# LayerNorm-2 transpose stage of the output-projection stream regrouped from four-tile chunks to two-tile pairs, with two staging buffers for the transposed activations

A Trainium2 kernel in raw Bass for eight cores, reviewed for correctness before it was run.

## The reference

~~~python
import numpy as np
import jax
import jax.numpy as jnp
def _softmax(x, axis=-1):
    return jax.nn.softmax(x, axis=axis)
def _gelu(x):
    return jax.nn.gelu(x, approximate=True)
def _silu(x):
    return jax.nn.silu(x)
def _sigmoid(x):
    return jax.nn.sigmoid(x)
def _layernorm(x, axis=-1, eps=1e-5):
    m = jnp.mean(x, axis=axis, keepdims=True)
    v = jnp.var(x, axis=axis, keepdims=True)
    return (x - m) / jnp.sqrt(v + eps)
def _scatter_add(tgt, idx, src, axis=0):
    return tgt.at[idx].add(src)
def _segment_sum(src, seg, n):
    return jax.ops.segment_sum(src, seg, n)
kernel_name = 'mk_adaln_d1_jaxref_1024_bcaef6'
def setup_inputs(seed: int = 0):
    np.random.seed(seed)
    _w = jnp.asarray
    def _L0_attn_setup():
        import jax, jax.numpy as jnp
        import numpy as np
        B, S, H = (8, 1024, 1024)
        HEADS = 8
        HD = H // HEADS
        LAMBDA_INIT = 0.8
        LN_EPS = 1e-05
        key = jax.random.key(seed)
        ks = jax.random.split(key, 16)
        xavier = float(np.sqrt(6.0 / (H + H)))
        inp = {'hidden_states': jax.random.normal(ks[0], (B, S, H), dtype=jnp.float32), 'Wq': jax.random.uniform(ks[1], (H, H), jnp.float32, -xavier, xavier), 'bq': jnp.zeros((H,), jnp.float32), 'Wk': jax.random.uniform(ks[2], (H, H), jnp.float32, -xavier, xavier), 'bk': jnp.zeros((H,), jnp.float32), 'Wv': jax.random.uniform(ks[3], (H, H), jnp.float32, -xavier, xavier), 'bv': jnp.zeros((H,), jnp.float32), 'Wo': jax.random.uniform(ks[4], (H, H), jnp.float32, -xavier, xavier), 'bo': jnp.zeros((H,), jnp.float32), 'lambda_q1': 0.02 * jax.random.normal(ks[5], (HD,), jnp.float32), 'lambda_k1': 0.02 * jax.random.normal(ks[6], (HD,), jnp.float32), 'lambda_q2': 0.02 * jax.random.normal(ks[7], (HD,), jnp.float32), 'lambda_k2': 0.02 * jax.random.normal(ks[8], (HD,), jnp.float32), 'ln_w': jnp.ones((H,), jnp.float32), 'ln_b': jnp.zeros((H,), jnp.float32)}
        return inp
    _L0_attn_in = _L0_attn_setup()
    def _L0_ffn_setup():
        import jax, jax.numpy as jnp
        import numpy as np
        N_EMBD = 1024
        N_STATE = 4096
        key = jax.random.key(seed)
        k_x, k_w1, k_b1, k_w2, k_b2 = jax.random.split(key, 5)
        x = jax.random.normal(k_x, (4, 2048, N_EMBD), dtype=jnp.float32)
        w1 = jax.random.normal(k_w1, (N_EMBD, N_STATE), dtype=jnp.float32) * (1.0 / np.sqrt(N_EMBD))
        b1 = jax.random.normal(k_b1, (N_STATE,), dtype=jnp.float32) * 0.02
        w2 = jax.random.normal(k_w2, (N_STATE, N_EMBD), dtype=jnp.float32) * (1.0 / np.sqrt(N_STATE))
        b2 = jax.random.normal(k_b2, (N_EMBD,), dtype=jnp.float32) * 0.02
        return {'x': x, 'w1': w1, 'b1': b1, 'w2': w2, 'b2': b2}
    _L0_ffn_in = _L0_ffn_setup()
    _L0_c = _w((lambda *s: np.random.randn(*s).astype(np.float32) * 0.05)(8, 1024))
    _L0_wmod = _w((lambda *s: np.random.randn(*s).astype(np.float32) * 0.05)(1024, 6 * 1024) * (1024 ** -0.5))
    _d = {
        "L0_attn_hidden_states": _L0_attn_in["hidden_states"],
        "L0_attn_Wq": _L0_attn_in["Wq"],
        "L0_attn_bq": _L0_attn_in["bq"],
        "L0_attn_Wk": _L0_attn_in["Wk"],
        "L0_attn_bk": _L0_attn_in["bk"],
        "L0_attn_Wv": _L0_attn_in["Wv"],
        "L0_attn_bv": _L0_attn_in["bv"],
        "L0_attn_Wo": _L0_attn_in["Wo"],
        "L0_attn_bo": _L0_attn_in["bo"],
        "L0_attn_lambda_q1": _L0_attn_in["lambda_q1"],
        "L0_attn_lambda_k1": _L0_attn_in["lambda_k1"],
        "L0_attn_lambda_q2": _L0_attn_in["lambda_q2"],
        "L0_attn_lambda_k2": _L0_attn_in["lambda_k2"],
        "L0_attn_ln_w": _L0_attn_in["ln_w"],
        "L0_attn_ln_b": _L0_attn_in["ln_b"],
        "L0_ffn_w1": _L0_ffn_in["w1"],
        "L0_ffn_b1": _L0_ffn_in["b1"],
        "L0_ffn_w2": _L0_ffn_in["w2"],
        "L0_ffn_b2": _L0_ffn_in["b2"],
        "L0_c": _L0_c,
        "L0_wmod": _L0_wmod,
    }
    _x0 = _d["L0_attn_hidden_states"]
    _d["L0_attn_hidden_states"] = jax.random.normal(jax.random.fold_in(jax.random.key(seed), 1), (8, 4096, 1024), dtype=_x0.dtype)
    del _x0
    return _d
def reference(L0_attn_hidden_states, L0_attn_Wq, L0_attn_bq, L0_attn_Wk, L0_attn_bk, L0_attn_Wv, L0_attn_bv, L0_attn_Wo, L0_attn_bo, L0_attn_lambda_q1, L0_attn_lambda_k1, L0_attn_lambda_q2, L0_attn_lambda_k2, L0_attn_ln_w, L0_attn_ln_b, L0_ffn_w1, L0_ffn_b1, L0_ffn_w2, L0_ffn_b2, L0_c, L0_wmod):
    def _L0_attn_ref(hidden_states, Wq, bq, Wk, bk, Wv, bv, Wo, bo, lambda_q1, lambda_k1, lambda_q2, lambda_k2, ln_w, ln_b):
        import jax, jax.numpy as jnp
        import numpy as np
        B, S, H = (8, 1024, 1024)
        HEADS = 8
        HD = H // HEADS
        LAMBDA_INIT = 0.8
        LN_EPS = 1e-05
        b, s, h = hidden_states.shape
        q = hidden_states @ Wq + bq
        k = hidden_states @ Wk + bk
        v = hidden_states @ Wv + bv
        q = q.reshape(b, s, HEADS, HD).transpose(0, 2, 1, 3)
        k = k.reshape(b, s, HEADS, HD).transpose(0, 2, 1, 3)
        v = v.reshape(b, s, HEADS, HD).transpose(0, 2, 1, 3)
        scores = jnp.einsum('bhqd,bhkd->bhqk', q, k) / jnp.sqrt(jnp.float32(HD))
        attn = jax.nn.softmax(scores, axis=-1)
        half = HEADS // 2
        v1 = jnp.concatenate([v[:, :half], v[:, :half]], axis=1)
        v2 = jnp.concatenate([v[:, half:], v[:, half:]], axis=1)
        out1 = jnp.einsum('bhqk,bhkd->bhqd', attn, v1)
        out2 = jnp.einsum('bhqk,bhkd->bhqd', attn, v2)
        lam1 = jnp.exp(jnp.sum(lambda_q1 * lambda_k1))
        lam2 = jnp.exp(jnp.sum(lambda_q2 * lambda_k2))
        lam = lam1 - lam2 + LAMBDA_INIT
        attn_out = out1 - lam * out2
        attn_out = attn_out.transpose(0, 2, 1, 3).reshape(b, s, h)
        mu = jnp.mean(attn_out, axis=-1, keepdims=True)
        var = jnp.var(attn_out, axis=-1, keepdims=True)
        normed = (attn_out - mu) / jnp.sqrt(var + LN_EPS) * ln_w + ln_b
        attn_out = (1.0 - LAMBDA_INIT) * normed
        return attn_out @ Wo + bo
    def _L0_ffn_ref(x, w1, b1, w2, b2):
        import jax, jax.numpy as jnp
        import numpy as np
        N_EMBD = 1024
        N_STATE = 4096
        h = jax.nn.gelu(jnp.einsum('bse,eh->bsh', x, w1) + b1, approximate=False)
        return jnp.einsum('bsh,he->bse', h, w2) + b2
    x = L0_attn_hidden_states
    mod = (_silu(L0_c) @ L0_wmod).reshape(L0_c.shape[0], 6, 1, -1)
    sa, ca, ga, sb, cb, gb = (mod[:, 0], mod[:, 1], mod[:, 2], mod[:, 3], mod[:, 4], mod[:, 5])
    ga = (2 * (ga >= 0) - 1) * jnp.maximum(jnp.abs(ga), 0.25)
    gb = (2 * (gb >= 0) - 1) * jnp.maximum(jnp.abs(gb), 0.25)
    h = _layernorm(x, axis=-1) * (1 + ca) + sa
    x = x + ga * _L0_attn_ref(h, L0_attn_Wq, L0_attn_bq, L0_attn_Wk, L0_attn_bk, L0_attn_Wv, L0_attn_bv, L0_attn_Wo, L0_attn_bo, L0_attn_lambda_q1, L0_attn_lambda_k1, L0_attn_lambda_q2, L0_attn_lambda_k2, L0_attn_ln_w, L0_attn_ln_b)
    h = _layernorm(x, axis=-1) * (1 + cb) + sb
    x = x + gb * _L0_ffn_ref(h, L0_ffn_w1, L0_ffn_b1, L0_ffn_w2, L0_ffn_b2)
    return x
~~~

## The kernel before

This version failed with a data race:

~~~text
RaceCondition: Single-core race (core 0)
WRITE(h2_1_142) without proper synchronization with prior op READ(h2_1_142) which is PE instruction #12932, but this WRITE is only synchronized with PE instructions through #12914.
Prior Instruction I-15913 :  PE Matmult out=[dt.bfloat16@sc1_set+1152:[[2048, 128], [1, 128]]] in=[dt.bfloat16@ident_b_78_set:[[128, 128], [1, 128]], dt.bfloat16@h2_1_142_set+256:[[1024, 128], [1, 128]]] start_tensor_calc=True stop_tensor_calc=True is_transpose=True tile_size=(128, 128) tile_position=(0, 0) 
Current Instruction I-25467 : DVE TensorScalarPtr out=[dt.bfloat16@h2_1_142_set:[[1024, 128], [1, 1024]]] in=[dt.float32@xo0_131_set:[[1024, 128], [1, 1024]], dt.float32@mvC1_114_set:[[2, 128], [1, 1]], dt.float32@rsC1_118_set:[[1, 128], [1, 1]]] op0=AluOpType.subtract reverse0=False op1=AluOpType.mult reverse1=False apply_transpose=False is_tensor_scalar_addr=False is_scalar_tensor_tensor=False is_tensor_tensor_scan=False negate_second_output=False  update:S[dve]++1
~~~

Parts that the change does not touch are left out, as marked.

~~~python
import numpy as np
from contextlib import ExitStack
import concourse.bass as bass
import concourse.mybir as mybir
from concourse.bass_utils import run_bass_kernel_spmd
F32 = mybir.dt.float32
BF16 = mybir.dt.bfloat16
AF = mybir.ActivationFunctionType
ALU = mybir.AluOpType
AXX = mybir.AxisListType.X
B, S, H, HEADS, HD, FF = 8, 4096, 1024, 8, 128, 4096
NT = S // 128
KT = H // 128
MT = FF // 128
CW = 512
NC = S // CW
QCW = 1024
NQC = S // QCW
EPS = 1e-5
ISQ = float(1.0 / np.sqrt(HD))
LAMBDA_INIT = 0.8
OUT_SCALE = 1.0 - LAMBDA_INIT
NEG_HALF_LN_HD = float(-0.5 * np.log(HD))
R0 = 16512
RV = R0 + 65536
RW = RV + 33024
SL = [RW + 32768, RW + 49152, RW + 65536]
EX = SL[2] + 16384
AO = EX + 6144
SQ = AO + 4096
STG = SQ + 2048
CN = STG + 16384
ENGINES = ("tensor", "scalar", "vector", "gpsimd", "sync")
SIGNAL = {"tensor": "pe", "scalar": "act", "vector": "dve", "gpsimd": "pl"}
class Prog:
    def __init__(self):
        self.streams = {e: [] for e in ENGINES}
        self.counts = {}
    def _put(self, eng, build, waits, sem, by):
        w = [t for t in waits if t is not None]
        self.streams[eng].append((build, w, sem, by))
# ... lines 42 to 44 left out
        return (sem, self.counts[sem])
    def op(self, eng, build, waits=(), sig=True):
        return self._put(eng, build, waits, SIGNAL[eng] if sig else None, 1)
    def dma(self, eng, dst, src, sem, waits=()):
        return self._put(eng, lambda e: e.dma_start(dst, src), waits, sem, 16)
    def last(self, sem):
        return (sem, self.counts[sem])
    def realize(self, block, sems):
        def section(eng):
            def body(e):
                seen = {}
                for build, waits, sem, by in self.streams[eng]:
                    for s, v in waits:
                        if seen.get(s, 0) < v:
# ... lines 59 to 69 left out
def build_nc():
    nc = bass.Bass("TRN2", target_bir_lowering=False)
    def din(name, shape):
        return nc.dram_tensor(name, shape, F32, kind="ExternalInput").ap()
# ... lines 74 to 82 left out
    out_d = nc.dram_tensor("out", [S, H], F32, kind="ExternalOutput").ap()
    ao_scr = nc.dram_tensor("ao_scr", [S, H], BF16, kind="Internal").ap()
    x1_scr = nc.dram_tensor("x1_scr", [S, H], F32, kind="Internal").ap()
    g_scr = nc.dram_tensor("g_scr", [2, H], F32, kind="Internal").ap()
    h2T_scr = nc.dram_tensor("h2T_scr", [NC, 128, KT * CW], BF16, kind="Internal").ap()
# ... lines 88 to 129 left out
    rec8 = const("rec8", 8, F32)
    nmx = [const("nmx%d" % i, NC, F32) for i in range(2)]
    bnd = [const("bnd%d" % i, 4, F32) for i in range(2)]
    bst = const("bst", 8 * 6, F32)
# ... lines 134 to 143 left out
    sc = [root.enter_context(nc.psum_tensor("sc%d" % i, [128, 1024], F32)) for i in range(2)]
    bk = [root.enter_context(nc.psum_tensor("bk%d" % i, [128, 512], F32)) for i in range(4)]
    def bank(i):
        if i < 4:
            return sc[i // 2][:, (i % 2) * 512:(i % 2 + 1) * 512]
        return bk[i - 4][:, :]
    def bank_bf(i):
        return bank(i).bitcast(BF16)
    free = [None] * 8
    def mm(out, lhsT, rhs, start, stop, waits=(), sig=False):
        return p.op("tensor", lambda e: e.matmul(out, lhsT, rhs, start=start, stop=stop,
                                                 skip_group_check=True), waits, sig)
    def tr(out, in_, waits=(), sig=False):
        return p.op("tensor", lambda e: e.transpose(out, in_, ident_b[:, :]), waits, sig)
    def act(out, in_, fn, waits=(), sig=True, bias=0.0, scale=1.0):
        return p.op("scalar", lambda e: e.activation(out, in_, fn, bias=bias, scale=scale),
                    waits, sig)
    def tt(out, a, b, op, waits=(), sig=True, eng="vector"):
        return p.op(eng, lambda e: e.tensor_tensor(out, a, b, op), waits, sig)
    def ts(out, a, s1, s2, op0, op1=None, waits=(), sig=True, eng="vector"):
        if op1 is None:
            return p.op(eng, lambda e: e.tensor_scalar(out, a, s1, None, op0), waits, sig)
        return p.op(eng, lambda e: e.tensor_scalar(out, a, s1, s2, op0, op1), waits, sig)
    def stt(out, a, s, b, op0, op1, waits=(), sig=True):
        return p.op("vector", lambda e: e.scalar_tensor_tensor(out, a, s, b, op0, op1),
                    waits, sig)
    def cp(out, a, waits=(), sig=True, eng="vector"):
        return p.op(eng, lambda e: e.tensor_copy(out, a), waits, sig)
    def memset(out, val, waits=(), sig=False, eng="gpsimd"):
        return p.op(eng, lambda e: e.memset(out, val), waits, sig)
    p.op("gpsimd", lambda e: e.iota(iota_t[:, :], pattern=[[-1, 128]], base=0,
                                    channel_multiplier=1,
# ... lines 176 to 184 left out
    for j in range(4):
        k_wm1.append(p.dma(
            "gpsimd", wm1v[:, :, j * 512:(j + 1) * 512],
            wmod_d[:, j * 512:(j + 1) * 512].rearrange("(k p) n -> p k n", p=128),
# ... lines 189 to 192 left out
    Wkd = Wk_d[:, :].rearrange("(k p) n -> p k n", p=128)
    p.dma("gpsimd", Wkv[:, :, 0:256], Wkd[:, :, 0:256], "wa")
    k_wa = p.dma("gpsimd", Wqv[:, :, 0:256], Wqd[:, :, 0:256], "wa")
    p.dma("gpsimd", Wkv[:, :, 256:H], Wkd[:, :, 256:H], "wb")
    k_wb = p.dma("gpsimd", Wqv[:, :, 256:H], Wqd[:, :, 256:H], "wb")
    for off, n, d in ((C_C, 8, c_d), (C_BQ, 8, bq_d), (C_BK, 8, bk_d), (C_LNW, 8, lnw_d),
                      (C_LNB, 8, lnb_d), (C_B1, 32, b1_d)):
        p.dma("sync", rows[off:off + n, :], d[:].rearrange("(k p) -> k p", p=128), "vec")
    for i, d in enumerate((lq1_d, lk1_d, lq2_d, lk2_d)):
        p.dma("sync", rows[C_L + i:C_L + i + 1, :], d[None, :], "vec")
    k_rows = p.last("vec")
    k_bv = p.dma("scalar", bvbc[:, :], bv_d[:].partition_broadcast(128), "bv")
    x_tok = {}
    norm_tok = {}
    def x_load(c):
        for i in range(4):
            t = 4 * c + i
            x_tok[t] = p.dma("sync", xr[i][:, :], x_d[t * 128:(t + 1) * 128, :], "x%d" % i,
                             [norm_tok.get(t - 4)])
    x_load(0)
    wvv = wv_st[:, :].rearrange("p (k n) -> p k n", k=KT)
# ... lines 214 to 226 left out
    free[7] = k_lam
    k_bveff = stt(bveff[:, :], bvbc[:, CW:H], lamneg[:, 0:1], bvbc[:, 0:CW],
                  ALU.mult, ALU.add, [k_lam, k_bv])
    for j in range(16):
        for kt in range(KT):
            k = mm(bank(6)[:, j:j + 1], wm1[:, kt * 2048 + j * 128:kt * 2048 + (j + 1) * 128],
                   silu_T[:, kt:kt + 1], kt == 0, kt == KT - 1,
                   [k_silu, k_wm1[j // 4]] if kt == 0 else (), sig=(j == 15 and kt == KT - 1))
    k_wm1_used = k
    stat_tok = {}
    def stats1(c):
        mv = mvA[c % 2]
        for i in range(4):
            k1 = p.op("vector", lambda e, i=i: e.bn_stats(
                bst[:, 12 * i:12 * i + 6], xr[i][:, 0:512]), [x_tok[4 * c + i]])
            k2 = p.op("vector", lambda e, i=i: e.bn_stats(
                bst[:, 12 * i + 6:12 * i + 12], xr[i][:, 512:1024]))
            k3 = p.op("vector", lambda e, i=i: e.bn_aggr(
                mv[:, 2 * i:2 * i + 2], bst[:, 12 * i:12 * i + 12]), [k2])
        mvv = mv[:, :].rearrange("p (i s) -> p i s", s=2)
        k4 = act(rsA[c % 2][:, :], mvv[:, :, 1], AF.Ln, [k3, k_const], bias=eps_c[:, 0:1])
        k5 = act(rsA[c % 2][:, :], rsA[c % 2][:, :], AF.Exp, [k4], scale=-0.5)
        k6 = stt(nmA[c % 2][:, :], mvv[:, :, 0], -1.0, rsA[c % 2][:, :], ALU.mult, ALU.mult, [k5])
        stat_tok[c] = (k5, k6)
    T_pe = {}
    def norm1(c):
        k5, k6 = stat_tok[c]
        for i in range(4):
            t = 4 * c + i
            w = [k5, k6, T_pe.get(c - 1)]
            if i < 2:
                norm_tok[t] = ts(h_bf[i][:, :], xr[i][:, :], mvA[c % 2][:, 2 * i:2 * i + 1],
# ... lines 259 to 264 left out
    def transpose1(c):
        for kp in range(4):
            b = kp % 2
            for k2 in range(2):
                kt = 2 * kp + k2
                for i in range(4):
                    k = tr(bank_bf(b)[:, k2 * 512 + i * 128:k2 * 512 + (i + 1) * 128],
                           h_bf[i][:, kt * 128:(kt + 1) * 128],
                           [free[b], norm_tok[4 * c + i]] if kt % 2 == 0 else (),
                           sig=(k2 == 1 and i == 3))
            T_pe[c] = k
            for k2 in range(2):
                kt = 2 * kp + k2
                dst = hT[:, kt * S + c * CW:kt * S + (c + 1) * CW]
                src = bank_bf(b)[:, k2 * 512:(k2 + 1) * 512]
                if b == 0:
                    f = ts(dst, src, caT[:, kt:kt + 1], saT[:, kt:kt + 1], ALU.mult, ALU.add,
                           [k, k_mod1[0]])
                else:
                    f = act(dst, src, AF.Identity, [k, k_mod1[0]],
                            bias=saT[:, kt:kt + 1], scale=caT[:, kt:kt + 1])
            free[b] = f
# ... lines 287 to 290 left out
    def vproj(c):
        for i in range(4):
            t = 4 * c + i
            b = 2 + i % 2
            for kt in range(KT):
                k = mm(bank(b), hT[:, kt * S + t * 128:kt * S + (t + 1) * 128],
                       Wvc[:, kt * CW:(kt + 1) * CW], kt == 0, kt == KT - 1,
                       [free[b], hT_tok[(c, 0)], hT_tok[(c, 1)], k_wvc[0]] if kt == 0 else (),
                       sig=kt == KT - 1)
# ... lines 300 to 305 left out
    def proj_mm(b, W, h, c, kt, waits=()):
        return mm(bank(b), W[:, kt * H + h * 128:kt * H + (h + 1) * 128],
                  hT[:, kt * S + c * CW:kt * S + (c + 1) * CW], kt == 0, kt == KT - 1,
                  waits, sig=kt == KT - 1)
    kq_tok = {}
    sq_free = [None, None]
    nrm_in = {}
    def qkproj(c):
        n = 0
        for h in range(2):
            for w, (W, dst, col) in enumerate(((Wk_sb, kS[h], C_BK), (Wq_sb, qS[h], C_BQ))):
                b = 4 + n % 2
                for kt in range(KT):
                    k = proj_mm(b, W, h, c, kt, [free[b], k_wa, hT_tok[(c, 0)], hT_tok[(c, 1)]]
                                if kt == 0 else ())
                free[b] = act(dst[:, c * CW:(c + 1) * CW], bank(b), AF.Identity,
                              [k, k_wm1_used], bias=vecT[:, col + h:col + h + 1])
                kq_tok[h] = free[b]
                nrm_in[(c, h, w)] = (dst, free[b])
                n += 1
    def norm_mm(b, sq, w, waits):
        return mm(bank(b)[64 * w:64 * w + 64, :], ones64[:, :], sq[:, :], True, True,
                  waits, sig=True)
    def norms1(c):
        for h in range(2):
            for w in range(2):
                dst, ev = nrm_in[(c, h, w)]
                src = dst[:, c * CW:(c + 1) * CW]
                ks = tt(sqA[w][:, :], src, src, ALU.mult, [ev, sq_free[w]], eng="gpsimd")
                sq_free[w] = k = norm_mm(6 + h, sqA[w], w, [ks, free[6 + h]])
            free[6 + h] = p.op("vector", lambda e, h=h: e.reduce_max(
# ... lines 337 to 355 left out
    norm1(0)
    p.dma("scalar", wvv[:, 0:4, :], Wvd[:, 0:4, :], "wv0", [k_wm1[1]])
    p.dma("scalar", wvv[:, 4:8, :], Wvd[:, 4:8, :], "wv1", [k_wm1[1]])
    x_load(1)
    stats1(1)
# ... lines 361 to 363 left out
    for kt in range(KT):
        k_wvc[0] = stt(Wvc[:, kt * CW:(kt + 1) * CW], wvv[:, kt, CW:H], lamneg[:, 0:1],
                       wvv[:, kt, 0:CW], ALU.mult, ALU.add,
                       [p.last("wv0"), k_lam] if kt == 0 else [p.last("wv1")] if kt == 4 else ())
    k_ones[0] = memset(v_aug[:, :].rearrange("p (t c) -> p t c", c=129)[:, :, 128:129], 1.0,
                       [k_wvc[0]], sig=True)
    norm1(1)
    for c in range(NC):
        vproj(c)
        if c >= 1:
            norms1(c - 1)
        if c + 1 < NC:
            transpose1(c + 1)
        qkproj(c)
        if c + 2 < NC:
            x_load(c + 2)
            stats1(c + 2)
            norm1(c + 2)
    norms1(NC - 1)
    for h in range(2):
        for _ in bound(h, 6 + h):
            pass
    def proj_fill(h, between):
        b = 7
        ks, qs, r = kS[h % 3], qS[h % 3], h % 2
        for c in range(NC):
            cs = slice(c * CW, (c + 1) * CW)
            for w, (W, dst, col) in enumerate(((Wk_sb, ks, C_BK), (Wq_sb, qs, C_BQ))):
                kt = 0
                for n in (2, 1, 1, 2, 1, 1):
# ... lines 394 to 396 left out
                    yield
                free[b] = ts(dst[:, cs], bank(b), vecT[:, col + h:col + h + 1], None, ALU.add,
                             waits=[k])
                kq_tok[h] = free[b]
                tt(sqF[w][:, :], dst[:, cs], dst[:, cs], ALU.mult, [free[b], sq_free[w]])
                yield
                yield
# ... lines 404 to 411 left out
    AVJ = [(0, 0), (0, 129), (0, 258), (1, 0), (1, 129), (1, 258), (2, 0), (2, 129)]
    NG = HEADS * NQC * NT
# ... lines 414 to 416 left out
    def emit_qk(g):
        h, qc = order[g // NT]
        kt = g % NT
        s = g % 2
        w = [kq_tok[h], exp_tok.get(g - 2)]
        if g < 2:
            w += [free[2 * s], free[2 * s + 1]]
# ... lines 424 to 427 left out
        exp_tok[g] = act(expT[g % 3][:, :], sc[s][:, :], AF.Exp,
                         [k, bneg_tok[h], av_pe.get(g - 3)], bias=Bneg[:, h:h + 1], scale=ISQ)
    def emit_av(g):
        h, qc = order[g // NT]
        kt = g % NT
        for j in range(8):
            b, off = AVJ[j]
            first = kt == 0 and off == 0
            last = kt == NT - 1 and j in (2, 5, 7)
            k = mm(bk[b][:, off:off + 129], expT[g % 3][:, j * 128:(j + 1) * 128],
                   v_aug[:, kt * 516 + (h % 4) * 129:kt * 516 + (h % 4 + 1) * 129],
                   first, kt == NT - 1,
                   ([exp_tok[g], v_tok[NT - 1], k_ones[0]] if j == 0 else [])
                   + ([free[4 + b]] if first else []),
                   sig=last or j == 7)
            if last:
                av_last[b] = k
        av_pe[g] = k
        if kt < NT - 1:
            return
        m = g // NT
        for b in range(3):
            n = 3 if b < 2 else 2
# ... lines 451 to 453 left out
            free[4 + b] = tt(
                ao_ch[m % 2][:, b * 384:b * 384 + n * 128].rearrange("p (j c) -> p j c", c=128),
                v[:, :, 0:128],
                rec8[:, 3 * b:3 * b + n].unsqueeze(2).to_broadcast([128, n, 128]),
                ALU.mult, [k, ao_tok.get(m - 2)])
        ao_tok[m] = p.dma(
            "sync", ao_scr[qc * QCW:(qc + 1) * QCW, h * 128:(h + 1) * 128]
            .rearrange("(j p) d -> p j d", p=128),
            ao_ch[m % 2][:, :].rearrange("p (j d) -> p j d", j=8), "ao%d" % (m % 2),
# ... lines 463 to 466 left out
    g_tok = {}
    sc_tok = [None]
    k_sr = [None]
    def mod2(j):
        b = 7
        col = (3 * H, 4 * H, 2 * H, 5 * H)[j // 2] + (j % 2) * 512
        if j == 0:
            k_sr[0] = cp(silu_r[:, :].rearrange("p (k n) -> p k n", k=KT),
                         silu_T[:, :].unsqueeze(2).to_broadcast([128, KT, 128]),
                         [k_silu, p.last("pe")])
        kw = p.dma("gpsimd", wms[:, :].rearrange("p (k n) -> p k n", k=KT),
                   wmod_d[:, col:col + 512].rearrange("(k p) n -> p k n", p=128), "wm0",
                   [p.last("pe")])
        for _ in range(12):
            yield
        if j < 4:
# ... lines 483 to 492 left out
            else:
                sc_tok[0] = free[b] = ts(cbT[:, 4 * j - 8:4 * j - 4], bank(b)[:, 0:4], 1.0, None,
                                         ALU.add, waits=[k])
            yield
            return
        for kt in range(KT):
# ... lines 499 to 501 left out
            yield
        old = g_tok.get(j - 1)
        k0 = ts(tg[0][:, :], bank(b), 0.0, 2.0, ALU.is_ge, ALU.mult, [k, old])
        k1 = free[b] = cp(tg[1][:, :], bank(b))
        k2 = stt(tg[2][:, :], tg[1][:, :], -1.0, tg[1][:, :], ALU.mult, ALU.max, [k1])
        yield
        k3 = ts(tg[2][:, :], tg[2][:, :], 0.25, None, ALU.max, waits=[k2])
        k4 = stt(tg[0][:, :], tg[0][:, :], -1.0, tg[2][:, :], ALU.add, ALU.mult, [k0, k3])
        g_tok[j] = p.dma("sync", g_scr[j // 2 - 2:j // 2 - 1, (j % 2) * 512:(j % 2 + 1) * 512],
                         tg[0][0:1, :], "gs%d" % (j % 2), [k4])
        yield
    Wo_sb = at("Wo_sb", KT * H, BF16, RW)
    ln_r = [at("ln_r%d" % i, KT * 128, BF16, STG + 8192 + 2048 * i) for i in range(2)]
    ga_b = at("ga_b", H, F32, STG)
    gabo = at("gabo", H, F32, STG + 4096)
    wo_tok = {}
    def wo_prep():
        b = 7
        done = p.last("pe")
        kd = p.last("dve")
        k_wo = p.dma("gpsimd", Wo_sb[:, :].rearrange("p (k n) -> p k n", k=KT),
                     Wo_d[:, :].rearrange("(k p) n -> p k n", p=128), "wo", [done])
        k_ga = p.dma("sync", ga_b[:, :], g_scr[0, :].partition_broadcast(128), "ga",
                     [done, kd, g_tok[4], g_tok[5]])
        k_bo = p.dma("sync", gabo[:, :], bo_d[:].partition_broadcast(128), "bo", [done, kd])
        for i, (col, f) in enumerate(((C_LNB, OUT_SCALE), (C_LNW, 2.0 ** -10))):
            kr = ts(ln_r[i][:, :].rearrange("p (k n) -> p k n", k=KT),
                    vecT[:, col:col + 8].unsqueeze(2).to_broadcast([128, KT, 128]), f, None,
                    ALU.mult, waits=[done, g_tok[6], g_tok[7]])
        for _ in range(22):
            yield
        for ch in range(2):
            cs = slice(ch * 512, (ch + 1) * 512)
            for i in range(2):
                for kt in range(KT):
                    k = mm(bank(b), ln_r[i][:, kt * 128:(kt + 1) * 128],
                           Wo_sb[:, kt * H + ch * 512:kt * H + (ch + 1) * 512],
                           kt == 0, kt == KT - 1, [free[b], kr, k_wo] if kt == 0 else (),
                           sig=kt == KT - 1)
                    if kt % 2 == 1:
                        yield
                if i == 0:
                    k1 = free[b] = tt(gabo[:, cs], bank(b), gabo[:, cs], ALU.add, [k, k_bo])
                    k2 = tt(gabo[:, cs], gabo[:, cs], ga_b[:, cs], ALU.mult, [k1, k_ga])
                    wo_tok["ga"] = ts(ga_b[:, cs], ga_b[:, cs], OUT_SCALE, None, ALU.mult,
                                      waits=[k2])
                    yield
                else:
                    for kt in range(KT):
                        w = Wo_sb[:, kt * H + ch * 512:kt * H + (ch + 1) * 512]
                        free[b] = stt(w, w, vecT[:, C_LNW + kt:C_LNW + kt + 1], bank(b),
                                      ALU.mult, ALU.subtract, [k])
                        if kt % 2 == 1:
                            yield
                    wo_tok["w"] = free[b]
    xo = [at("xo%d" % i, H, F32, RW + 16384 + 4096 * i) for i in range(3)]
    tmp = [at("tmp%d" % i, 512, F32, RW + 28672 + 2048 * i) for i in range(2)]
    aoR = [at("aoR%d" % i, H, BF16, SL[2] + 2048 * i) for i in range(2)]
    aoT = [at("aoT%d" % i, H, BF16, SL[2] + 4096 + 2048 * i) for i in range(2)]
    h2T = at("h2T", KT * CW, BF16, SL[2] + 8192)
    h2 = [at("h2_%d" % i, H, BF16, STG + 8192 + 2048 * i) for i in range(4)]
    xg_tok, rs_tok, aoT_tok, Ta_pe, wo_pe, x1_tok, st_tok, h2_tok, Th_pe, h2T_tok = (
        {} for _ in range(10))
    tmp_tok = [None, None]
    ln2_tok = {}
    aos_tok = {}
    def rstd(mv, rs, k, t):
        k = ts(rs[:, :], mv[:, 1:2], EPS, None, ALU.add, waits=[k], eng="gpsimd")
        return tt(rs[:, :], rs[:, :], nh_c[:, :], ALU.pow, [k], eng="gpsimd")
    def o_front(t):
        i, s = t % 2, t % 3
        kx = p.dma("sync", xo[s][:, :], x_d[t * 128:(t + 1) * 128, :], "xo%d" % s,
                   [st_tok.get(t - 3), ln2_tok.get(t - 3), wo_tok["w"]])
        ka = p.dma("sync", aoR[i][:, :], ao_scr[t * 128:(t + 1) * 128, :], "ar%d" % i,
                   [ao_tok[8 * 3 + 2 * (t // 8)], ao_tok[8 * 3 + 2 * (t // 8) + 1],
                    Ta_pe.get(t - 2), aos_tok.get(t - 2), wo_tok["w"]])
        xg_tok[t] = tt(xo[s][:, :], xo[s][:, :], gabo[:, :], ALU.add, [kx, wo_tok["ga"]],
                       eng="gpsimd")
        o = 24 * (t % 2)
        for hf in range(2):
            k = p.op("vector", lambda e, hf=hf: e.bn_stats(
                bst[:, o + 6 * hf:o + 6 * hf + 6], aoR[i][:, hf * 512:(hf + 1) * 512]), [ka])
        aos_tok[t] = k
        k = p.op("vector", lambda e: e.bn_aggr(mvB[t % 4][:, :], bst[:, o:o + 12]), [k])
        rs_tok[t] = rstd(mvB[t % 4], rsB[t % 4], k, t)
        Ta_pe[t] = ka
    def o_Ta(t, b, eng):
        i = t % 2
        for kt in range(KT):
            k = tr(bank_bf(b)[:, kt * 128:(kt + 1) * 128], aoR[i][:, kt * 128:(kt + 1) * 128],
                   [free[b], Ta_pe[t]] if kt == 0 else (), sig=kt == KT - 1)
        Ta_pe[t] = k
        if eng == "vector":
            free[b] = cp(aoT[i][:, :], bank_bf(b), [k, wo_pe.get(t - 2)])
        else:
            free[b] = act(aoT[i][:, :], bank_bf(b), AF.Copy, [k, wo_pe.get(t - 2)])
        aoT_tok[t] = free[b]
    def o_mm(t, ch, b, kts):
        for kt in kts:
            k = mm(bank(b), aoT[t % 2][:, kt * 128:(kt + 1) * 128],
                   Wo_sb[:, kt * H + ch * 512:kt * H + (ch + 1) * 512], kt == 0, kt == KT - 1,
                   [free[b], aoT_tok[t], wo_tok["w"]] if kt == 0 else (), sig=kt == KT - 1)
        wo_pe[t] = k
        return k
    def o_evac(t, ch, b, k):
        cs = slice(ch * 512, (ch + 1) * 512)
        s = t % 3
        free[b] = stt(tmp[ch][:, :], bank(b), rsB[t % 4][:, 0:1], ga_b[:, cs],
                      ALU.mult, ALU.mult, [k, rs_tok[t], tmp_tok[ch], wo_tok["ga"]])
        tmp_tok[ch] = x1_tok[(t, ch)] = tt(xo[s][:, cs], xo[s][:, cs], tmp[ch][:, :], ALU.add,
                                           [free[b], xg_tok[t]], eng="gpsimd")
    def o_ln2(t, eng):
        s = t % 3
        st_tok[t] = p.dma("sync", x1_scr[t * 128:(t + 1) * 128, :], xo[s][:, :], "xs%d" % s,
                          [x1_tok[(t, 0)], x1_tok[(t, 1)]])
        o = 24 * (t % 2) + 12
        for hf in range(2):
            k = p.op("vector", lambda e, hf=hf: e.bn_stats(
                bst[:, o + 6 * hf:o + 6 * hf + 6], xo[s][:, hf * 512:(hf + 1) * 512]),
                [x1_tok[(t, hf)]])
        k = p.op("vector", lambda e: e.bn_aggr(mvC[t % 4][:, :], bst[:, o:o + 12]), [k])
        ln2_tok[t] = rstd(mvC[t % 4], rsC[t % 4], k, t)
    def o_norm2(t):
        ln2_tok[t] = h2_tok[t] = ts(h2[t % 4][:, :], xo[t % 3][:, :], mvC[t % 4][:, 0:1],
                                    rsC[t % 4][:, 0:1], ALU.subtract, ALU.mult,
                                    [ln2_tok[t], Th_pe.get(t // 4 - 1), wo_tok["w"]])
    def o_Th(c, kp, b, eng):
        for k2 in range(2):
            kt = 2 * kp + k2
            for i in range(4):
                k = tr(bank_bf(b)[:, k2 * 512 + i * 128:k2 * 512 + (i + 1) * 128],
                       h2[i][:, kt * 128:(kt + 1) * 128],
                       [free[b], h2_tok[4 * c + i]] if k2 == 0 else (), sig=k2 == 1 and i == 3)
        Th_pe[c] = k
        for k2 in range(2):
            kt = 2 * kp + k2
            dst, src = h2T[:, kt * CW:(kt + 1) * CW], bank_bf(b)[:, k2 * 512:(k2 + 1) * 512]
            w = [k, sc_tok[0], h2T_tok.get(c - 1)]
            if eng == "vector":
                free[b] = ts(dst, src, cbT[:, kt:kt + 1], sbT[:, kt:kt + 1], ALU.mult, ALU.add, w)
            else:
                free[b] = act(dst, src, AF.Identity, w, bias=sbT[:, kt:kt + 1],
                              scale=cbT[:, kt:kt + 1])
        if kp == 3:
            h2T_tok[c] = p.dma("sync", h2T_scr[c, :, :], h2T[:, :], "ht", [free[b]])
    def o_stream(t0, t1, banks, engs, end):
        nb = [0]
        def nxt():
            nb[0] += 1
            return banks[nb[0] % len(banks)]
        def ready(t):
            return t >= NT or (8 * 3 + 2 * (t // 8) + 1) in ao_tok
        if t0 == 0:
            while not ready(0):
                yield
            o_front(0)
            o_front(1)
            for _ in range(14):
                yield
            o_Ta(0, nxt(), engs[0])
            yield
        for t in range(t0, t1):
            b = nxt()
            o_mm(t, 0, b, (0, 1, 2))
            yield
            o_mm(t, 0, b, (3, 4, 5))
            yield
            o_evac(t, 0, b, o_mm(t, 0, b, (6, 7)))
            if t >= 1:
                o_norm2(t - 1)
            yield
            if t + 1 < NT:
                while not ready(t + 1):
                    yield
                o_Ta(t + 1, nxt(), engs[0])
            yield
            b = nxt()
            o_mm(t, 1, b, (0, 1, 2))
            yield
            o_mm(t, 1, b, (3, 4, 5))
            yield
            o_evac(t, 1, b, o_mm(t, 1, b, (6, 7)))
            if t + 2 < NT:
                while not ready(t + 2):
                    yield
                o_front(t + 2)
            o_ln2(t, engs[1])
            yield
            if t >= 5 and t % 4 != 0 or t >= 8:
                pass
            if t >= 5:
                c, kp = (t - 5) // 4, (t - 5) % 4
                o_Th(c, kp, nxt(), engs[2])
            yield
        if end:
            o_norm2(NT - 1)
            for q in range(NT - 5, NT):
                o_Th(q // 4, q % 4, nxt(), engs[2])
                yield
    w1_sb = at("w1_sb", KT * FF, BF16, R0)
    k_w1 = []
    def load_w1():
        done = p.last("pe")
        for q in range(4):
            k_w1.append(p.dma(
                "gpsimd", w1_sb[:, :].rearrange("p (k f) -> p k f", k=KT)[:, :, q * 1024:(q + 1) * 1024],
                w1_d[:, :].rearrange("(k p) f -> p k f", p=128)[:, :, q * 1024:(q + 1) * 1024],
                "w1%d" % q, [done]))
    T_ATT = 22
    def head67():
        yield from bound(7, 7)
        yield from wo_prep()
        load_w1()
        yield from o_stream(0, T_ATT, [7], ("vector", "vector", "vector"), False)
    def head_fill(h):
        if h >= 1:
            yield from bound(h + 1, 7)
        yield from proj_fill(h + 2, {3: mod2(2 * h), 7: mod2(2 * h + 1)} if h < 4 else {})
    fill = None
    for g in range(NG + 2):
        seg = g // (NQC * NT)
        if g < NG:
            emit_qk(g)
            if g % (NQC * NT) == 0 and seg <= 6:
                if fill is not None:
                    for _ in fill:
                        pass
                fill = head_fill(seg) if seg < 6 else head67()
        n = 6 if g % NT == 2 else 1
        if seg < 4 and g % 4 == 3:
            n += 1
        for _ in range(n):
            next(fill, None)
        if g >= 2:
            emit_av(g - 2)
    for i in range(4):
        free[i] = exp_tok[NG - 2 + i // 2]
    k_att = p.last("pe")
    for _ in fill:
        pass
    EX_end = exp_tok[NG - 1]
    w2c = [at("w2c%d" % i, H, BF16, RV + 2048 * i if i < 16 else SL[0] + 2048 * (i - 16))
           for i in range(MT)]
    k_w2 = []
    w2lo = at("w2lo", 16 * H, BF16, RV)
    w2hi = at("w2hi", 16 * H, BF16, SL[0])
    for q in range(4):
        half, o = (w2lo, w2hi)[q // 2], (q % 2) * 8
        k_w2.append(p.dma(
            "gpsimd", half[:, :].rearrange("p (k n) -> p k n", k=16)[:, o:o + 8, :],
            w2_d[:, :].rearrange("(k p) n -> p k n", p=128)[:, 8 * q:8 * q + 8, :],
            "w2%d" % q, [k_att]))
    h2F = [at("h2F0", KT * CW, BF16, EX), h2T]
    k_h2F = {}
    def load_h2(b, waits):
        k_h2F[b] = p.dma("scalar" if b == 0 else "sync", h2F[b % 2][:, :], h2T_scr[b, :, :],
                         "hf%d" % (b % 2), [h2T_tok[b]] + waits)
    load_h2(0, [k_att, ao_tok[NG // NT - 1], ao_tok[NG // NT - 2]])
    for _ in o_stream(T_ATT, NT, [7, 0, 1, 2, 3, 4, 5, 6], ("scalar", "vector", "scalar"), True):
        pass
    g_sb = [at("g%d" % i, CW, BF16, RW + 1024 * i) for i in range(MT)]
    x1f = [at("x1f%d" % i, H, F32, o) for i, o in enumerate(
        (SL[2], SL[2] + 4096, STG + 8192, STG + 12288))]
    gb_b = at("gb_b", H, F32, STG)
    gbb2 = at("gbb2", H, F32, STG + 4096)
    yt = [at("yt%d" % i, 512, F32, EX + 8192 + 2048 * i) for i in range(2)]
    o_end = [p.last("pe"), p.last("dve"), p.last("pl"), p.last("act")]
    k_gb = p.dma("sync", gb_b[:, :], g_scr[1, :].partition_broadcast(128), "ga",
                 o_end + [g_tok[6], g_tok[7]])
    k_b2 = p.dma("sync", gbb2[:, :], b2_d[:].partition_broadcast(128), "bo", o_end)
    k_gbb2 = tt(gbb2[:, :], gbb2[:, :], gb_b[:, :], ALU.mult, [k_gb, k_b2], eng="gpsimd")
    UB = (0, 1, 2)
    YB = (3, 4, 5, 6)
    f_tok, out_tok, y_pe, xb_tok = {}, {}, {}, {}
    yt_tok = [None, None]
    nu = 0
    gelu_tok = {}
    def load_x1(t):
        s = t % 4
        kx = p.dma("sync", x1f[s][:, :], x1_scr[t * 128:(t + 1) * 128, :], "xf%d" % s,
                   (o_end if t < 4 else [out_tok[t - 4]])
                   + [st_tok[NT - 1], st_tok[NT - 2], st_tok[NT - 3], h2T_tok[NC - 1]])
        xb_tok[t] = tt(x1f[s][:, :], x1f[s][:, :], gbb2[:, :], ALU.add, [kx, k_gbb2],
                       eng="gpsimd")
    for b in range(NC):
        for mt in range(MT):
            ub = UB[nu % 3]
            nu += 1
            for kt in range(KT):
                k = mm(bank(ub), w1_sb[:, kt * FF + mt * 128:kt * FF + (mt + 1) * 128],
                       h2F[b % 2][:, kt * CW:(kt + 1) * CW], kt == 0, kt == KT - 1,
                       [free[ub], k_h2F[b], k_w1[mt // 8]] if kt == 0 else (), sig=kt == KT - 1)
            w = [k]
            if b == 0 and mt == 16:
                w += o_end + [st_tok[NT - 1], st_tok[NT - 2], st_tok[NT - 3]]
            gelu_tok[mt] = free[ub] = act(g_sb[mt][:, :], bank(ub), AF.Gelu, w,
                                          bias=vecT[:, C_B1 + mt:C_B1 + mt + 1])
        u_pe = k
        if b == 0:
            load_h2(1, [h2T_tok[NC - 1]])
        if b + 2 < NC:
            pass
        for i in range(4):
            t = 4 * b + i
            if b == 0 and i == 0:
                load_x1(0)
                load_x1(1)
            if t + 2 < NT:
                load_x1(t + 2)
            for ch in range(2):
                yb = YB[(2 * t + ch) % 4]
                cs = slice(ch * 512, (ch + 1) * 512)
                for kt in range(MT):
                    k = mm(bank(yb), g_sb[kt][:, i * 128:(i + 1) * 128],
                           w2c[kt][:, ch * 512:(ch + 1) * 512], kt == 0, kt == MT - 1,
                           ([free[yb]] if kt == 0 else []) + [gelu_tok[kt], k_w2[kt // 8]],
                           sig=kt == MT - 1)
                free[yb] = tt(yt[ch][:, :], bank(yb), gb_b[:, cs], ALU.mult, [k, k_gb])
                f_tok[(t, ch)] = tt(x1f[t % 4][:, cs], x1f[t % 4][:, cs], yt[ch][:, :], ALU.add,
                                    [free[yb], xb_tok[t]])
            out_tok[t] = p.dma("sync", out_d[t * 128:(t + 1) * 128, :], x1f[t % 4][:, :],
                               "so%d" % (t % 4), [f_tok[(t, 1)]])
        if b + 2 < NC:
            load_h2(b + 2, [u_pe])
    p.op("sync", lambda e: e.nop(), [out_tok[NT - 4 + i] for i in range(4)], sig=False)
    sems = {s: root.enter_context(nc.semaphore(s)) for s in p.counts}
    with nc.Block() as block:
        p.realize(block, sems)
    root.close()
    return nc
_NC_CACHE = None
def kernel(**inputs):
    global _NC_CACHE
    if _NC_CACHE is None:
        _NC_CACHE = build_nc()
    nc = _NC_CACHE
    x = np.ascontiguousarray(inputs["L0_attn_hidden_states"])
    c = np.ascontiguousarray(inputs["L0_c"])
    shared = {
# ... lines 841 to 874 left out
~~~

## The change

The stream that follows attention normalises each 128-token tile into one of four `h2` buffers, transposes it, applies the second modulation and stores the result to `h2T_scr` for the FFN. The change transposes tiles in pairs, in two half-steps of four feature blocks each, so that a pair is consumed before its `h2` slots are needed again. The single 8 KiB `h2T` buffer becomes two 4 KiB pair buffers with their own semaphores `ht0` and `ht1`. The FFN loads wait for both pairs of a chunk.

~~~diff
--- before.py
+++ after.py
@@ -557,9 +557,10 @@
     xo = [at("xo%d" % i, H, F32, RW + 16384 + 4096 * i) for i in range(3)]
     tmp = [at("tmp%d" % i, 512, F32, RW + 28672 + 2048 * i) for i in range(2)]
     aoR = [at("aoR%d" % i, H, BF16, SL[2] + 2048 * i) for i in range(2)]
     aoT = [at("aoT%d" % i, H, BF16, SL[2] + 4096 + 2048 * i) for i in range(2)]
-    h2T = at("h2T", KT * CW, BF16, SL[2] + 8192)
+    h2T = [at("h2T%d" % i, KT * 256, BF16, SL[2] + 8192 + 4096 * i) for i in range(2)]
+    h2T_ev = {}
     h2 = [at("h2_%d" % i, H, BF16, STG + 8192 + 2048 * i) for i in range(4)]
     xg_tok, rs_tok, aoT_tok, Ta_pe, wo_pe, x1_tok, st_tok, h2_tok, Th_pe, h2T_tok = (
         {} for _ in range(10))
     tmp_tok = [None, None]
@@ -623,28 +624,36 @@
         ln2_tok[t] = rstd(mvC[t % 4], rsC[t % 4], k, t)
     def o_norm2(t):
         ln2_tok[t] = h2_tok[t] = ts(h2[t % 4][:, :], xo[t % 3][:, :], mvC[t % 4][:, 0:1],
                                     rsC[t % 4][:, 0:1], ALU.subtract, ALU.mult,
-                                    [ln2_tok[t], Th_pe.get(t // 4 - 1), wo_tok["w"]])
-    def o_Th(c, kp, b, eng):
-        for k2 in range(2):
-            kt = 2 * kp + k2
-            for i in range(4):
-                k = tr(bank_bf(b)[:, k2 * 512 + i * 128:k2 * 512 + (i + 1) * 128],
-                       h2[i][:, kt * 128:(kt + 1) * 128],
-                       [free[b], h2_tok[4 * c + i]] if k2 == 0 else (), sig=k2 == 1 and i == 3)
-        Th_pe[c] = k
-        for k2 in range(2):
-            kt = 2 * kp + k2
-            dst, src = h2T[:, kt * CW:(kt + 1) * CW], bank_bf(b)[:, k2 * 512:(k2 + 1) * 512]
-            w = [k, sc_tok[0], h2T_tok.get(c - 1)]
+                                    [ln2_tok[t], Th_pe.get(t // 2 - 2), wo_tok["w"]])
+    def o_Th(P, f, b, eng):
+        for k4 in range(4):
+            kt = 4 * f + k4
+            for i in range(2):
+                t = 2 * P + i
+                k = tr(bank_bf(b)[:, k4 * 256 + i * 128:k4 * 256 + (i + 1) * 128],
+                       h2[t % 4][:, kt * 128:(kt + 1) * 128],
+                       [free[b], h2_tok[t]] if k4 == 0 else (), sig=k4 == 3 and i == 1)
+        Th_pe[P] = k
+        buf = h2T[P % 2]
+        for k4 in range(4):
+            kt = 4 * f + k4
+            dst = buf[:, kt * 256:(kt + 1) * 256]
+            src = bank_bf(b)[:, k4 * 256:(k4 + 1) * 256]
+            w = [k, sc_tok[0], h2T_tok.get(P - 2)]
             if eng == "vector":
                 free[b] = ts(dst, src, cbT[:, kt:kt + 1], sbT[:, kt:kt + 1], ALU.mult, ALU.add, w)
             else:
                 free[b] = act(dst, src, AF.Identity, w, bias=sbT[:, kt:kt + 1],
                               scale=cbT[:, kt:kt + 1])
-        if kp == 3:
-            h2T_tok[c] = p.dma("sync", h2T_scr[c, :, :], h2T[:, :], "ht", [free[b]])
+        h2T_ev[(P, f)] = free[b]
+        if f == 1:
+            h2T_tok[P] = p.dma(
+                "sync", h2T_scr[P // 2, :, :].rearrange("p (k n) -> p k n", k=KT)
+                [:, :, (P % 2) * 256:(P % 2 + 1) * 256],
+                buf[:, :].rearrange("p (k n) -> p k n", k=KT), "ht%d" % (P % 2),
+                [h2T_ev[(P, 0)], free[b]])
     def o_stream(t0, t1, banks, engs, end):
         nb = [0]
         def nxt():
             nb[0] += 1
@@ -686,18 +695,15 @@
                     yield
                 o_front(t + 2)
             o_ln2(t, engs[1])
             yield
-            if t >= 5 and t % 4 != 0 or t >= 8:
-                pass
-            if t >= 5:
-                c, kp = (t - 5) // 4, (t - 5) % 4
-                o_Th(c, kp, nxt(), engs[2])
+            if t >= 2:
+                o_Th(t // 2 - 1, t % 2, nxt(), engs[2])
             yield
         if end:
             o_norm2(NT - 1)
-            for q in range(NT - 5, NT):
-                o_Th(q // 4, q % 4, nxt(), engs[2])
+            for f in range(2):
+                o_Th(NT // 2 - 1, f, nxt(), engs[2])
                 yield
     w1_sb = at("w1_sb", KT * FF, BF16, R0)
     k_w1 = []
     def load_w1():
@@ -750,13 +756,13 @@
         k_w2.append(p.dma(
             "gpsimd", half[:, :].rearrange("p (k n) -> p k n", k=16)[:, o:o + 8, :],
             w2_d[:, :].rearrange("(k p) n -> p k n", p=128)[:, 8 * q:8 * q + 8, :],
             "w2%d" % q, [k_att]))
-    h2F = [at("h2F0", KT * CW, BF16, EX), h2T]
+    h2F = [at("h2F%d" % i, KT * CW, BF16, o) for i, o in enumerate((EX, SL[2] + 8192))]
     k_h2F = {}
     def load_h2(b, waits):
         k_h2F[b] = p.dma("scalar" if b == 0 else "sync", h2F[b % 2][:, :], h2T_scr[b, :, :],
-                         "hf%d" % (b % 2), [h2T_tok[b]] + waits)
+                         "hf%d" % (b % 2), [h2T_tok[2 * b], h2T_tok[2 * b + 1]] + waits)
     load_h2(0, [k_att, ao_tok[NG // NT - 1], ao_tok[NG // NT - 2]])
     for _ in o_stream(T_ATT, NT, [7, 0, 1, 2, 3, 4, 5, 6], ("scalar", "vector", "scalar"), True):
         pass
     g_sb = [at("g%d" % i, CW, BF16, RW + 1024 * i) for i in range(MT)]
@@ -779,9 +785,9 @@
     def load_x1(t):
         s = t % 4
         kx = p.dma("sync", x1f[s][:, :], x1_scr[t * 128:(t + 1) * 128, :], "xf%d" % s,
                    (o_end if t < 4 else [out_tok[t - 4]])
-                   + [st_tok[NT - 1], st_tok[NT - 2], st_tok[NT - 3], h2T_tok[NC - 1]])
+                   + [st_tok[NT - 1], st_tok[NT - 2], st_tok[NT - 3], h2T_tok[NT // 2 - 1], h2T_tok[NT // 2 - 2]])
         xb_tok[t] = tt(x1f[s][:, :], x1f[s][:, :], gbb2[:, :], ALU.add, [kx, k_gbb2],
                        eng="gpsimd")
     for b in range(NC):
         for mt in range(MT):
@@ -797,9 +803,9 @@
             gelu_tok[mt] = free[ub] = act(g_sb[mt][:, :], bank(ub), AF.Gelu, w,
                                           bias=vecT[:, C_B1 + mt:C_B1 + mt + 1])
         u_pe = k
         if b == 0:
-            load_h2(1, [h2T_tok[NC - 1]])
+            load_h2(1, [h2T_tok[NT // 2 - 1], h2T_tok[NT // 2 - 2]])
         if b + 2 < NC:
             pass
         for i in range(4):
             t = 4 * b + i
~~~

## The check

The check is the build for the chip, then a run in the instruction-level simulator with its race detector on. The run must end, and the outputs must be finite and agree with the reference within bounds. The ways it can end:

A. it passes
B. a data race: two accesses to the same memory (SBUF, PSUM or DRAM) that nothing orders, a PSUM bank conflict among them
C. a semaphore race: a wait that different increments can meet, or an increment or clear that is not ordered with a wait and can change what the wait sees
D. deadlock or hang: instructions wait on each other for ever, whether the build finds the cycle, the simulator stops, or the run times out
E. NaN or inf turns up in an output or on the way
F. wrong values: finite, but they differ from the reference by more than the check allows
G. a read of memory that was never written or still holds another tile's data, or an access out of bounds
H. the build refuses the kernel: no space, an operand or instruction that the hardware rules do not allow, or a check of the builder such as low-precision accumulation
I. the chip stops the program with an error

## The review, before the run

The old fault was one of emission order. `o_norm2(t)` waited for `Th_pe.get(t // 4 - 1)` while later steps of that chunk's transposes were not yet emitted.

**h2 slots.**
- Writer: `o_norm2(t)` on VectorE into `h2[t % 4]`, emitted in trip t+1.
- Readers: both steps of pair `t // 2`.
- The slot's previous tile is t-4, in pair `t // 2 - 2`, which is the index in `Th_pe.get(t // 2 - 2)`.
- Step f=1 of pair Q is emitted in trip 2Q+3. For Q = t//2 - 2 that is trip 2(t//2) - 1, at most t-1, so the token is the final one.
- Example: `o_norm2(21)` in trip 22 waits for pair 8, whose f=1 ran in trip 19.
- RAW: trip 2P+2 emits f=0, after `o_norm2(2P+1)` in the same trip. Each k4==0 transpose waits for its own `h2_tok[t]`.

**Coverage.** Trips 2..31 emit pairs 0..14, both steps. The tail emits `o_norm2(31)` and then pair 15. That makes 32 steps. The split at `T_ATT = 22` falls between pairs 9 and 10.

**h2T buffers.**
- Evacuations wait for `h2T_tok.get(P - 2)`, the DMA that last read the same buffer. It is emitted in trip 2P-1, before trip 2P+2.
- The store waits for `[h2T_ev[(P, 0)], free[b]]`. Each is the last of four evacuations on one in-order engine.
- The first writes fall on `qS[2]`. `k` comes after all head-5 QK matmuls in PE order.

**Semaphores.** `ht0` and `ht1` each have one store outstanding, because the next store on either depends on evacuations that waited for the previous one. The DMA page of the Trainium skill asks for one semaphore per in-flight slot, which this satisfies. Every wait names a token already emitted, and streams run in emission order, so no cycle can form.

**Layout.**
- Transposes fill `k4 * 256 + i * 128`, at most 1024 bf16 columns, which is one 2 KiB bank.
- The store goes to columns `(P % 2) * 256` of each 512-wide block. That equals `(t % 4) * 128` for the first tile of the pair, so `h2F` sees the old layout.

**FFN loads.**
- `load_h2(b)` waits for pairs 2b and 2b+1.
- `h2F1` covers SL[2]+8192..16384, exactly both pair buffers. `load_h2(1, ...)` waits for pairs 14 and 15, their last readers.
- `load_h2(0)` needs pairs 0 and 1, emitted in the drained fill.
- Later reloads wait for `u_pe`.

**Tail PSUM banks.** Entry tokens for banks 0-3 are `exp_tok`, for 4-6 the AV evacuations, and for 7 the stream. The rotation honours `free[b]`, and the four evacuations of a step share one engine.

**Tail syncs once implied by VectorE.** With ScalarE evacuating, the explicit waits must suffice.
- `aoR` reload waits for `Ta_pe.get(t - 2)` and `aos_tok`.
- `aoT` waits for `wo_pe.get(t - 2)`.
- `xo` waits for `st_tok` and `ln2_tok`, already replaced by the norm2 token when `o_front(t + 2)` is emitted.
- `tmp` waits for `tmp_tok`.

**FFN aliases.**
- `g_sb` 0-15 lie over `Wo_sb`, ordered by PE.
- `g_sb` 16-31 lie over `xo` and `tmp`, and wait for `o_end` plus three `st_tok` (slots 1, 0, 2).
- `x1f` waits for `o_end`.
- `yt[0]` lies over `ao_ch[1]`. Its AO store is ordered before it through `ka` and `k_h2F[0]`.
- `w2` waits for `k_att`.

**Numerics.** The earlier grouping overwrote h2 before transposing it. The new order reads each tile intact. Erf GELU, the gates and the centred `Wo` algebra match the reference.

**Least trust.** The tail after trip 22 and the whole FFN deserve it. The earlier failing write, `xo0`/`mvC1` into `h2_1`, is tile 21 in trip 22, so that run stopped before them. No unordered pair was found there.

Chances: A 86, B 5, C 1, D 1, E 1, F 4, G 1, H 1, I 0.

Forecast: A

## The result

The version read memory that it had not written, or went out of bounds.

~~~text
RuntimeError: Attempt to read data for sbuf tensor w2c0_147 (id: 110) accessed memory that's potentially conflicting with
  - w2lo_179 (line 91, 
~~~

## The repair

A later version passed the same check. Against the failing version:

~~~diff
--- before.py
+++ after.py
@@ -740,20 +740,18 @@
             next(fill, None)
         if g >= 2:
             emit_av(g - 2)
     for i in range(4):
         free[i] = exp_tok[NG - 2 + i // 2]
     k_att = p.last("pe")
     for _ in fill:
         pass
     EX_end = exp_tok[NG - 1]
-    w2c = [at("w2c%d" % i, H, BF16, RV + 2048 * i if i < 16 else SL[0] + 2048 * (i - 16))
-           for i in range(MT)]
     k_w2 = []
     w2lo = at("w2lo", 16 * H, BF16, RV)
     w2hi = at("w2hi", 16 * H, BF16, SL[0])
     for q in range(4):
         half, o = (w2lo, w2hi)[q // 2], (q % 2) * 8
         k_w2.append(p.dma(
             "gpsimd", half[:, :].rearrange("p (k n) -> p k n", k=16)[:, o:o + 8, :],
             w2_d[:, :].rearrange("(k p) n -> p k n", p=128)[:, 8 * q:8 * q + 8, :],
             "w2%d" % q, [k_att]))
@@ -813,19 +811,19 @@
                 load_x1(0)
                 load_x1(1)
             if t + 2 < NT:
                 load_x1(t + 2)
             for ch in range(2):
                 yb = YB[(2 * t + ch) % 4]
                 cs = slice(ch * 512, (ch + 1) * 512)
                 for kt in range(MT):
                     k = mm(bank(yb), g_sb[kt][:, i * 128:(i + 1) * 128],
-                           w2c[kt][:, ch * 512:(ch + 1) * 512], kt == 0, kt == MT - 1,
+                           (w2lo, w2hi)[kt // 16][:, kt % 16 * H + ch * 512:kt % 16 * H + (ch + 1) * 512], kt == 0, kt == MT - 1,
                            ([free[yb]] if kt == 0 else []) + [gelu_tok[kt], k_w2[kt // 8]],
                            sig=kt == MT - 1)
                 free[yb] = tt(yt[ch][:, :], bank(yb), gb_b[:, cs], ALU.mult, [k, k_gb])
                 f_tok[(t, ch)] = tt(x1f[t % 4][:, cs], x1f[t % 4][:, cs], yt[ch][:, :], ALU.add,
                                     [free[yb], xb_tok[t]])
             out_tok[t] = p.dma("sync", out_d[t * 128:(t + 1) * 128, :], x1f[t % 4][:, :],
                                "so%d" % (t % 4), [f_tok[(t, 1)]])
         if b + 2 < NC:
             load_h2(b + 2, [u_pe])
~~~

## Which parts matter

Each of these was run through the same check:

- only the part of the repair at lines 822 to 822 (from `w2c[kt][:, ch * 512:(ch + 1) * 512], kt == 0, kt == MT - 1,`) of the failing version: passed the check

## Why

The fault is that the second FFN weight is written under one tensor name and read under another. It lies in lines that the change did not touch. `kernel before` already has them, and its run reported the `h2_1` race instead.

Three pieces make it.

- The FFN section declares `w2c` with `at("w2c%d" % i, H, BF16, RV + 2048 * i if i < 16 else SL[0] + 2048 * (i - 16))`, giving 32 tensors of 2048 bytes per partition.
- It then declares `w2lo = at("w2lo", 16 * H, BF16, RV)` and `w2hi = at("w2hi", 16 * H, BF16, SL[0])` over the same addresses. The four DMAs write through these, with `half, o = (w2lo, w2hi)[q // 2], (q % 2) * 8`.
- The second FFN matmul reads `w2c[kt][:, ch * 512:(ch + 1) * 512]`. Nothing shown writes through any `w2c` name.

The addresses agree. Block `kt` of `w2lo` starts at `kt * H` bf16 elements, which is `2048 * kt` bytes after `RV`, exactly where `w2c[kt]` starts. `w2hi` matches the upper 16 in the same way from `SL[0]`.

The order in time is also right. DMA `q` carries blocks `8q` to `8q + 7`, and the matmul waits for `k_w2[kt // 8]`.

The simulator tracks which tensor owns the bytes. When the DMAs land, the bytes belong to `w2lo` and `w2hi`. The first matmul in code order that reads a `w2c` tensor is at b = 0, i = 0, ch = 0, kt = 0, and it names `w2c[0]`. The tool refuses a read "for sbuf tensor w2c0_147" because its memory is "potentially conflicting with" `w2lo_179`. The suffixes fit the declarations: 147 plus 32 `w2c` tensors gives 179 for `w2lo`.

The repair line that matters replaces the operand by `(w2lo, w2hi)[kt // 16][:, kt % 16 * H + ch * 512:kt % 16 * H + (ch + 1) * 512]`. The read now goes through the tensor that the DMA wrote. The run of that line alone passed the check, so it is sufficient. Deleting the `w2c` list only removes names that nothing uses any more.

The repair changes neither the bytes read nor any wait. It puts the tensor name in agreement with the writer, which is all that was wrong.

The regrouping of `o_Th`, `h2T` and the `ht0`/`ht1` stores has nothing to do with this message. The failing version with the one operand changed passed, so that part also meets the check.

The evidence leaves some things open. The tool message is cut off after "line 91,", so any further conflicting tensor it named is not shown. The definition of `at` is among the omitted lines, so that its last argument is a byte address per partition is inferred from how it is used.

## On a chip

By the code the fault should do no harm on a chip: `w2c[kt]` and block `kt` of `w2lo` or `w2hi` start at the same byte, and the matmul waits for the DMA that filled it. The SBUF page of the Trainium skill describes an engine operand as a start address with steps, which carries no tensor name. No chip run is shown.

## The review in hindsight

The review missed it. Under "FFN aliases" it closed the weights with "`w2` waits for `k_att`." That settles when the DMA may overwrite the old contents. It says nothing about the name under which the matmul reads them.

The step did not ask whether two tensors over the same address are interchangeable once the accesses are ordered. The simulator does not grant that.

The code shows the mismatch of names before any run. Take the operand `w2c[kt]` and look for an instruction that writes to `w2c`: there is none. The DMAs that load the second weight into those bytes have `half`, which is `w2lo` or `w2hi`, as destination. By contrast, `h2F[b % 2]` is both the destination in `load_h2` and the operand of the first FFN matmul.

The review did point at the right region, saying the tail "and the whole FFN deserve it" and that the earlier run had stopped before them. Its checks there, on ordering, layout and numerics, did not compare the tensor name in a read with the name last written; it ended with "No unordered pair was found there", and gave G one chance in a hundred. Its work on the pair transposes agrees with the passing run.

## What to carry to other kernels

Where tensors are placed by hand at overlapping addresses, check for every read that the tensor named in the operand is the one the last writer named. Equal bytes and a correct semaphore wait did not satisfy this simulator.

When a change repairs an early failure, review the code behind the old stopping point as if it were new, because unchanged lines there may never have been reached.
